# A change to a kernel

A Trainium2 kernel in Tile for eight cores. Each change is traced through the code before it is run; then its result is given, and at the end why.

## The inputs

From the reference program:

~~~python
kernel_name = 'mk_flamingo_gated_d1_seqx_r4_cf50c5'
~~~

The reference program's inputs, by name, type and shape, before any split over the cores:

~~~text
x: bfloat16 [8, 256, 512]
ctx_2048: bfloat16 [8, 256, 512]
g_xattn: bfloat16 [1]
g_ffn: bfloat16 [1]
L0_xattn_Wq: bfloat16 [512, 512]
L0_xattn_Wk: bfloat16 [128, 512]
L0_xattn_Wv: bfloat16 [128, 512]
L0_xattn_Wfc: bfloat16 [512, 512]
L0_xattn_bfc: bfloat16 [512]
L0_ffn_router_weight: bfloat16 [8, 512]
L0_ffn_sh_gate: bfloat16 [2048, 512]
L0_ffn_sh_up: bfloat16 [2048, 512]
L0_ffn_sh_down: bfloat16 [512, 2048]
L0_ffn_r_gate: bfloat16 [256, 512]
L0_ffn_r_up: bfloat16 [256, 512]
L0_ffn_r_down: bfloat16 [512, 256]
~~~

## The kernel

This version passes the check below.

~~~python
from concourse import mybir
from concourse.masks import make_identity
from concourse.replica_groups import get_cc_xor_peer_info
BF = mybir.dt.bfloat16
F32 = mybir.dt.float32
I32 = mybir.dt.int32
AF = mybir.ActivationFunctionType
OP = mybir.AluOpType
AX = mybir.AxisListType
ALL = ("core_a", "core_b", "hbm")
SHIFT = 0.14
PAD = 12
S_LO, S_HI = 1e-32, 1e34
def input_shard_spec():
    return {
        "x": (ALL, None, None),
        "ctx_2048": (ALL, None, None),
        "L0_xattn_Wfc": (ALL, None),
        "L0_ffn_sh_gate": (ALL, None),
        "L0_ffn_sh_up": (ALL, None),
        "L0_ffn_sh_down": (None, ALL),
        "L0_ffn_r_gate": (ALL, None),
        "L0_ffn_r_up": (ALL, None),
        "L0_ffn_r_down": (ALL, None),
    }
def kernel(tc, ins, outs):
    nc = tc.nc
    out = outs[0]
    from contextlib import ExitStack
    PE, ACT, DVE, POOL = mybir.EngineType.PE, mybir.EngineType.Activation, mybir.EngineType.DVE, mybir.EngineType.Pool
    with ExitStack() as ctx:
        cst = ctx.enter_context(tc.sbuf_pool(name="cst", bufs=1))
        wk = ctx.enter_context(tc.sbuf_pool(name="wk", bufs=2))
        ps = ctx.enter_context(tc.psum_pool(name="ps", bufs=1))
        def T(shape, dt, name):
            return cst.tile(shape, dt, name=name)
        def bank(tag, shape, dt=F32, bufs=1):
            return ps.tile(list(shape), dt, name=tag, tag=tag, bufs=bufs)
        SC = lambda shape=(128, 2, 512), dt=F32: bank("sc", shape, dt, bufs=2)
        GU = lambda shape=(128, 512), dt=F32: bank("gu", shape, dt, bufs=2)
        M = lambda shape=(128, 512), dt=F32: bank("m", shape, dt)
        DN = lambda shape=(128, 512), dt=F32: bank("dn", shape, dt)
        cs = lambda c: slice(c * 128, (c + 1) * 128)
        ctx.enter_context(tc.manual_schedule(engines={PE, ACT, DVE, POOL}))
        x_sb = T([128, 2, 512], BF, "x_sb")
        ctx_sb = T([128, 2, 512], BF, "ctx_sb")
        wk_sb = T([128, 512], BF, "wk_sb")
        wv_sb = T([128, 512], BF, "wv_sb")
        wq_sb = T([128, 4, 512], BF, "wq_sb")
        fc_sb = T([64, 512], BF, "fc_sb")
        g_sb = T([128, 2, 512], BF, "g_sb")
        u_sb = T([128, 2, 512], BF, "u_sb")
        d_sb = T([128, 4, 256], BF, "d_sb")
        rg_sb = T([32, 512], BF, "rg_sb")
        ru_sb = T([32, 512], BF, "ru_sb")
        rd_sb = T([64, 256], BF, "rd_sb")
        rt_sb = T([8, 512], BF, "rt_sb")
        bfc_sb = T([128, 512], BF, "bfc_sb")
        gx_sb = T([128, 2], BF, "gx_sb")
        xv = ins["x"][0].rearrange("(t p) d -> p t d", p=128)
        wqv = ins["L0_xattn_Wq"].rearrange("(b p) d -> p b d", p=128)
        gv = ins["L0_ffn_sh_gate"].rearrange("(b p) d -> p b d", p=128)
        uv = ins["L0_ffn_sh_up"].rearrange("(b p) d -> p b d", p=128)
        sp, aq = nc.sync.dma_start, nc.scalar.dma_start
        sp(out=x_sb[:, 0], in_=xv[:, 0])
        aq(out=wq_sb[:, 0:2], in_=wqv[:, 0:2])
        sp(out=wk_sb[:], in_=ins["L0_xattn_Wk"][:, :])
        aq(out=ctx_sb[:], in_=ins["ctx_2048"][0].rearrange("(t p) d -> p t d", p=128))
        sp(out=x_sb[:, 1], in_=xv[:, 1])
        sp(out=fc_sb[:], in_=ins["L0_xattn_Wfc"][:, :])
        sp(out=rg_sb[:], in_=ins["L0_ffn_r_gate"][:, :])
        sp(out=ru_sb[:], in_=ins["L0_ffn_r_up"][:, :])
        sp(out=g_sb[:, 0], in_=gv[:, 0])
        sp(out=u_sb[:, 0], in_=uv[:, 0])
        sp(out=wq_sb[:, 2:4], in_=wqv[:, 2:4])
        sp(out=wv_sb[:], in_=ins["L0_xattn_Wv"][:, :])
        sp(out=gx_sb[:, 0:1], in_=ins["g_xattn"][:].partition_broadcast(128))
        sp(out=gx_sb[:, 1:2], in_=ins["g_ffn"][:].partition_broadcast(128))
        sp(out=g_sb[:, 1], in_=gv[:, 1])
        sp(out=u_sb[:, 1], in_=uv[:, 1])
        sp(out=d_sb[:], in_=ins["L0_ffn_sh_down"].rearrange("(b p) d -> p b d", p=128))
        sp(out=rd_sb[:], in_=ins["L0_ffn_r_down"][:, :])
        sp(out=rt_sb[:], in_=ins["L0_ffn_router_weight"][:, :])
        sp(out=bfc_sb[:], in_=ins["L0_xattn_bfc"][:].partition_broadcast(128))
        wz = T([128, 512], BF, "wz")
        nc.vector.memset(wz[:].bitcast(F32), 0.0)
        mhalf = T([128, 1], F32, "mhalf")
        nc.vector.memset(mhalf[:], -0.5)
        warm = T([128, 1], F32, "warm")
        nc.scalar.activation(warm[:], mhalf[:], AF.Exp)
        ones = T([128, 128], BF, "ones")
        nc.gpsimd.memset(ones[:], 1.0)
        ident = T([128, 128], BF, "ident")
        make_identity(nc, ident[:])
        va = T([128, 2, 8, 17], BF, "va")
        nc.gpsimd.memset(va[:], 1.0)
        par = T([128, 2], F32, "par")
        for r in range(2):
            nc.vector.tensor_reduce(par[:, r:r + 1], ident[:].rearrange("p (j e) -> p j e", e=32)[:, :, 16 * r:16 * r + 16], axis=AX.XY, op=OP.add)
        wqT = T([128, 4, 4, 128], BF, "wqT")
        wkT = T([128, 4, 128], BF, "wkT")
        wvT = T([128, 4, 128], BF, "wvT")
        V, A, G = nc.vector.tensor_copy, nc.scalar.copy, nc.gpsimd.tensor_copy
        def ln_stats(src, tagp):
            st = wk.tile([128, 6], F32, name=tagp + "st")
            nc.vector.bn_stats(st[:], src)
            return ln_rest(st, tagp)
        def ln_rest(st, tagp):
            mv = wk.tile([128, 2], F32, name=tagp + "mv")
            nc.vector.bn_aggr(mv[:], st[:])
            ve = wk.tile([128, 1], F32, name=tagp + "ve")
            nc.vector.tensor_scalar(ve[:], mv[:, 1:2], 1e-5, None, op0=OP.add)
            rs = wk.tile([128, 1], F32, name=tagp + "rs")
            nc.gpsimd.tensor_tensor(rs[:], ve[:], mhalf[:], op=OP.pow)
            return mv, rs
        def ln_apply(dst, src, mv, rs):
            nc.vector.tensor_scalar(dst, src, mv[:, 0:1], rs[:], op0=OP.subtract, op1=OP.mult)
        ctxT = T([128, 4, 256], BF, "ctxT")
        xn = T([128, 2, 512], BF, "xn")
        xnT = T([128, 2, 4, 128], BF, "xnT")
        kT = T([128, 2, 256], BF, "kT")
        qT = T([128, 2, 512], BF, "qT")
        def wq_T(b, pt):
            for c in range(4):
                nc.tensor.transpose(pt[:, c, :], wq_sb[:, b, cs(c)], ident[:])
        def wq_cp(b, pt, cp):
            cp(wqT[:, :, :, 32 * b:32 * b + 32].rearrange("p c h (g d) -> p c g h d", d=16),
               pt[:].rearrange("p c (g h d) -> p c g h d", g=2, d=16))
        def T4(pt, src, cols=4):
            for c in range(cols):
                nc.tensor.transpose(pt[:, c, :], src[:, cs(c)], ident[:])
        LO, HI, FULL = slice(0, 64), slice(64, 128), slice(0, 128)
        def q_mm(t, rr, pq, hhs=range(4)):
            for hh in hhs:
                for c in range(4):
                    nc.tensor.matmul(pq[rr, cs(hh % (pq.shape[1] // 128))], wqT[:, c, hh, rr], xnT[:, t, c, :], start=(c == 0), stop=(c == 3))
        def q_cp(t, rr, pq, cp, c=slice(0, 512)):
            cp(qT[rr, t, c], pq[rr, c] if pq.shape[1] == 512 else pq[rr, :])
        def k_mm(pk, kt):
            for c in range(4):
                nc.tensor.matmul(pk[:, cs(kt)], wkT[:, c, :], ctxT[:, c, cs(kt)], start=(c == 0), stop=(c == 3))
        def k_cp(pk, r, kt):
            nc.vector.tensor_scalar(kT[:, r, cs(kt)], pk[:, cs(kt)], par[:, r:r + 1], None, op0=OP.mult)
        def heat(tile_, n):
            for _ in range(n):
                nc.tensor.matmul(tile_, ones[:], wz[:, 0:tile_.shape[-1]], start=True, stop=True)
        P = [T([128, 2, 2, 2, 4, 128], BF, f"P{s}") for s in range(2)]
        at = [T([128, 512], BF, f"at{t}") for t in range(2)]
        aT = [T([128, 4, 128], BF, f"aT{t}") for t in range(2)]
        den = T([128, 4, 16], F32, "den")
        def p2_tile(t, s, k, mT=None):
            kt, r2 = k // 2, k % 2
            sc = SC()
            for i in range(2):
                r = slice(64 * s + 32 * i, 64 * s + 32 * i + 32)
                nc.tensor.matmul(sc[:, i, :], kT[r, r2, cs(kt)], qT[r, t, :], start=True, stop=(mT is None))
                if mT is not None:
                    nc.tensor.matmul(sc[:, i, :], mT[0][r, r2, :], mT[1][r], start=False, stop=True)
            nc.scalar.activation(P[s][:, kt, r2].rearrange("p i h q -> p (i h q)"), sc[:].rearrange("p i n -> p (i n)"), AF.Exp,
                                 scale=0.25, bias=cb[:] if mT is None else 0.0)
        def av(t, s, pool=None):
            po = (pool or M)([128, 16, 17])
            for j in range(4):
                for hh in range(4):
                    for kt in range(2):
                        nc.tensor.matmul(po[:, 4 * j + hh, :], P[s][:, kt, j % 2, j // 2, hh, :], va[:, kt, 4 * s + j, :],
                                         start=(kt == 0), stop=(kt == 1))
            rc = den[:, 2 * t + s, :].rearrange("p (h o) -> p h o", o=1)
            nc.vector.reciprocal(rc, po[:, :, 16:17])
            nc.vector.tensor_tensor(at[t][:, s * 256:(s + 1) * 256].rearrange("p (h d) -> p h d", d=16),
                                    po[:, :, 0:16], rc.broadcast_to([128, 16, 16]), op=OP.mult)
        def at_T(t, s, pool, cp):
            pa = pool([128, 2, 128], BF)
            T4(pa, at[t][:, s * 256:(s + 1) * 256], 2)
            cp(aT[t][:, 2 * s:2 * s + 2, :], pa[:])
        pA = T([128, 512], BF, "pA")
        pB = T([128, 1024], BF, "pB")
        pC = T([128, 1024], BF, "pC")
        pD = T([128, 1152], BF, "pD")
        aA = T([128, 8, 512], BF, "aA")
        aB = T([128, 8, 1024], BF, "aB")
        aC = T([128, 8, 1024], BF, "aC")
        aD = T([128, 8, 1152], BF, "aD")
        rtT = T([128, 4, 8], BF, "rtT")
        def tr(groups, cps, pool=None):
            pt = (pool or GU)([128, sum(n * len(srcs) for _, srcs, n in groups)], BF)
            o = 0
            for _, srcs, n in groups:
                for sap in srcs:
                    nc.tensor.transpose(pt[:, o:o + n], sap, ident[0:n, 0:n])
                    o += n
            o = 0
            for (dst, srcs, n), cp in zip(groups, cps):
                if cp is not None:
                    cp(dst, pt[:, o:o + n * len(srcs)])
                o += n * len(srcs)
        def send(a, p):
            with tc.collective(replica_groups=[list(range(8))], shared_outs=[a[:]], sems=1) as cc:
                inc = cc.remote_dma_broadcast_einops(a[:], p[:], remote_sem=cc.sems[0], repeat="R p f -> S p R f")
                cc.wait_inc(cc.sems[0], inc, acquire=[a[:]])
        C4 = lambda t_: [t_[:, cs(c)] for c in range(4)]
        cv = lambda a, o, c, n: a[:, :, o:o + c * n].rearrange("p r (c n) -> p r c n", c=c)
        fcw = cv(aA, 0, 4, 64)
        rgw, ruw = cv(aA, 256, 4, 32), cv(aA, 384, 4, 32)
        gw = [cv(aB, 0, 4, 128), cv(aC, 0, 4, 128)]
        uw = [cv(aB, 512, 4, 128), cv(aC, 512, 4, 128)]
        dw = aD[:, :, 0:1024]
        rdw = cv(aD, 1024, 2, 64)
        rgp = T([128, 2, 4, 128], BF, "rgp")
        rup = T([128, 2, 4, 128], BF, "rup")
        x1 = T([128, 2, 512], F32, "x1")
        xn2T = T([128, 2, 4, 128], BF, "xn2T")
        tg = T([128, 2], F32, "tg")
        tgh = T([128, 1], F32, "tgh")
        bt = T([128, 512], F32, "bt")
        xb = T([128, 2, 512], F32, "xb")
        def fc_mm(t, s, pf):
            for c in (2 * s, 2 * s + 1):
                nc.tensor.matmul(pf[:], aT[t][:, c, :], fcw[:, :, c, :], start=(c == 0), stop=(c == 3))
        def chain1(t, pf):
            nc.vector.scalar_tensor_tensor(x1[:, t, :], pf[:].rearrange("p r n -> p (r n)"), tg[:, 0:1], xb[:, t, :], op0=OP.mult, op1=OP.add)
            return ln_stats(x1[:, t, :], "l2")
        def chain2(t, ln):
            xn2 = wk.tile([128, 512], BF, name="xn2")
            ln_apply(xn2[:], x1[:, t, :], *ln)
            return xn2
        def chain3(t, xn2, pool, cp=V):
            pa = pool([128, 4, 128], BF)
            T4(pa, xn2)
            cp(xn2T[:, t], pa[:])
        ys = [T([128, 8, 512], BF, f"ys{t}") for t in range(2)]
        CUTS = [(0, 256), (256, 384), (384, 512)]
        yh = [T([128, 8, 256], BF, f"yh{i}") for i in range(2)]
        hs = [[T([128, 2, 128], BF, f"h{t}{k}") for k in range(9)] for t in range(2)]
        cw = [T([128, 1], F32, f"cw{t}") for t in range(2)]
        rhs = lambda t, c: xn2T[:, t, c, :]
        def router(t):
            pl = M([128, 8])
            for c in range(4):
                nc.tensor.matmul(pl[:], rhs(t, c), rtT[:, c, :], start=(c == 0), stop=(c == 3))
            top = wk.tile([128, 8], F32, name="top")
            nc.vector.max(top[:], pl[:])
            nt = wk.tile([128, 1], F32, name="nt")
            nc.vector.tensor_scalar(nt[:], top[:, 0:1], -1.0, None, op0=OP.mult)
            e2 = wk.tile([128, 2], F32, name="e2")
            sm = wk.tile([128, 1], F32, name="sm")
            nc.scalar.activation(e2[:], top[:, 0:2], AF.Exp, bias=nt[:], accum_out=sm[:])
            def rest():
                rs = wk.tile([128, 1], F32, name="rsm")
                nc.vector.reciprocal(rs[:], sm[:])
                w2 = wk.tile([128, 2], F32, name="w2")
                nc.vector.tensor_scalar(w2[:], e2[:], rs[:], None, op0=OP.mult)
                nc.vector.tensor_reduce(cw[t][:], w2[:], axis=AX.X, op=OP.add)
                nc.vector.tensor_tensor(cw[t][:], cw[t][:], tgh[:], op=OP.mult)
            return rest
        def gu(t, k, pg):
            if k == 0:
                ws = [lambda c, w=w, q=q: w[:, q, c, :] for w in (rgp, rup) for q in range(2)]
            else:
                b, rp = (k - 1) // 4, (k - 1) % 4
                ws = [lambda c, w=w[b], r=2 * rp + i: w[:, r, c, :] for w in (gw, uw) for i in range(2)]
            for n, w in enumerate(ws):
                for c in range(4):
                    nc.tensor.matmul(pg[:, n, :], w(c), rhs(t, c), start=(c == 0), stop=(c == 3))
            th = wk.tile([128, 2, 128], F32, name="th", bufs=3)
            nc.scalar.activation(th[:], pg[:, 0:2, :], AF.Tanh, scale=0.5)
            return th, pg
        def gu2(t, k, st):
            th, pg = st
            a = wk.tile([128, 2, 128], F32, name="sa", bufs=3)
            nc.vector.scalar_tensor_tensor(a[:], th[:], 1.0, pg[:, 0:2, :], op0=OP.add, op1=OP.mult)
            nc.vector.tensor_tensor(hs[t][k][:], a[:], pg[:, 2:4, :], op=OP.mult)
        x1r = [T([128, 512], F32, f"x1r{t}") for t in range(2)]
        def dn_r(t, pd):
            for q in range(2):
                nc.tensor.matmul(pd[:], hs[t][0][:, q, :], rdw[:, :, q, :], start=(q == 0), stop=(q == 1))
            nc.vector.scalar_tensor_tensor(x1r[t][:], pd[:].rearrange("p r n -> p (r n)"), cw[t][:], x1[:, t, :], op0=OP.mult, op1=OP.add)
        def dn_s(t, k, pd):
            b, rp = (k - 1) // 4, (k - 1) % 4
            for i in range(2):
                nc.tensor.matmul(pd[:], hs[t][k][:, i, :], dw[:, 2 * rp + i, b * 512:(b + 1) * 512],
                                 start=(k == 1 and i == 0), stop=(k == 8 and i == 1))
        def dn_h(k, cut, pd):
            b, rp = (k - 1) // 4, (k - 1) % 4
            for i in range(2):
                nc.tensor.matmul(pd[:], hs[1][k][:, i, :], dw[:, 2 * rp + i, b * 512 + cut[0]:b * 512 + cut[1]],
                                 start=(k == 1 and i == 0), stop=(k == 8 and i == 1))
        def y_h(i, pd):
            b, e = CUTS[i]
            y = T([128, e - b], BF, f"yo{i}")
            nc.vector.scalar_tensor_tensor(y[:], pd[:], tgh[:], x1r[1][:, b:e], op0=OP.mult, op1=OP.add)
            return y
        def end_h(ysrc):
            n = len(CUTS)
            with tc.collective(replica_groups=[list(range(8))], shared_outs=[y[:] for y in yh], sems=n) as cc:
                for arm in tc.SwitchCoreId([POOL], n=128):
                    rank = arm.logical % 8
                    peer = get_cc_xor_peer_info(arm.logical, rank, node_id_4=arm.node_id_4)
                    for i, (b, e) in enumerate(CUTS):
                        o = b % 256
                        cc.remote_dma(yh[b // 256][:, rank, o:o + e - b], ysrc[i][:], remote_sem=cc.sems[i], pid=peer.peer_pid,
                                      routing_id=peer.peer_routing_id, dma_engine_mask=peer.peer_dma_mask)
                    if rank == 0:
                        inc = sum(bin(get_cc_xor_peer_info(arm.logical + r, r, node_id_4=arm.node_id_4).peer_dma_mask).count("1")
                                  for r in range(8))
                        for i, (b, e) in enumerate(CUTS):
                            cc.wait_inc(cc.sems[i], inc, acquire=[yh[b // 256][:]])
            for i in range(2):
                nc.sync.dma_start(out=out[:, 128:256, i * 256:(i + 1) * 256].rearrange("r p d -> p r d"), in_=yh[i][:])
        def end(t, pd):
            y = T([128, 512], BF, f"y{t}")
            nc.vector.scalar_tensor_tensor(y[:], pd[:], tgh[:], x1r[t][:], op0=OP.mult, op1=OP.add)
            send(ys[t], y)
            nc.sync.dma_start(out=out[:, t * 128:(t + 1) * 128, :].rearrange("r p d -> p r d"), in_=ys[t][:])
        G4 = (128, 4, 128)
        B4 = ([128, 4, 128], BF)
        hot = DN()
        heat(hot[:], 7)
        ln0 = ln_stats(x_sb[:, 0, :], "l1")
        q0, q1 = GU(*B4), GU(*B4)
        wq_T(0, q0)
        wq_T(1, q1)
        wq_cp(1, q1, A)
        ln_apply(xn[:, 0, :], x_sb[:, 0, :], *ln0)
        wq_cp(0, q0, V)
        px = M(*B4)
        T4(px, xn[:, 0, :])
        V(xnT[:, 0], px[:])
        pc = SC(*B4)
        T4(pc, ctx_sb[:, 0])
        A(ctxT[:, :, cs(0)], pc[:])
        pw = DN(*B4)
        T4(pw, wk_sb)
        V(wkT[:], pw[:])
        pc = SC(*B4)
        T4(pc, ctx_sb[:, 1])
        pqa, pqb = GU((128, 256)), M((128, 256))
        q_mm(0, LO, pqa, (0, 1))
        qm, km = T([128, 1], BF, "qm"), T([128, 1], BF, "km")
        nc.vector.tensor_reduce(qm[LO, :], pqa[LO, :], axis=AX.X, op=OP.max, apply_absolute_value=True)
        q_cp(0, LO, pqa, A, slice(0, 256))
        pk = DN((128, 256))
        k_mm(pk, 0)
        nc.vector.tensor_reduce(km[LO, :], pk[LO, 0:128], axis=AX.X, op=OP.max, apply_absolute_value=True)
        k_cp(pk, 0, 0)
        q_mm(0, LO, pqb, (2, 3))
        q_cp(0, LO, pqb, A, slice(256, 512))
        A(ctxT[:, :, cs(1)], pc[:])
        pcb = SC((128, 1))
        nc.tensor.matmul(pcb[:], qm[LO, :].broadcast_to([64, 128]), km[LO, :], start=True, stop=True)
        cb = T([128, 1], F32, "cb")
        nc.vector.tensor_scalar(cb[:], pcb[:], -SHIFT / 16, None, op0=OP.mult)
        k_cp(pk, 1, 0)
        q2, q3 = GU(*B4), GU(*B4)
        wq_T(2, q2)
        wq_T(3, q3)
        p2_tile(0, 0, 0)
        wq_cp(2, q2, V)
        wq_cp(3, q3, V)
        st1 = wk.tile([128, 6], F32, name="l1st")
        nc.vector.bn_stats(st1[:], x_sb[:, 1, :])
        nc.scalar.activation(tg[:], gx_sb[:], AF.Tanh)
        k_mm(pk, 1)
        p2_tile(0, 0, 1)
        k_cp(pk, 0, 1)
        k_cp(pk, 1, 1)
        ln1 = ln_rest(st1, "l1")
        pq = GU()
        q_mm(0, HI, pq, (0, 1))
        p2_tile(0, 0, 2)
        q_mm(0, HI, pq, (2, 3))
        q_cp(0, HI, pq, V)
        ln_apply(xn[:, 1, :], x_sb[:, 1, :], *ln1)
        p2_tile(0, 0, 3)
        ptA = M((128, 512), BF)
        tr([(pA[:, 0:256], C4(fc_sb), 64), (pA[:, 256:512], C4(rg_sb) + C4(ru_sb), 32)], [None, None], lambda *a: ptA)
        V(pA[:], ptA[:])
        send(aA, pA)
        nc.gpsimd.tensor_scalar(tgh[:], tg[:, 1:2], 0.5, None, op0=OP.mult)
        nc.gpsimd.tensor_scalar(bt[:], bfc_sb[:], tg[:, 0:1], None, op0=OP.mult)
        nc.gpsimd.tensor_tensor(xb[:, 0, :], x_sb[:, 0, :], bt[:], op=OP.add)
        p2_tile(0, 1, 0)
        pt = GU(*B4)
        T4(pt, wv_sb)
        V(wvT[:], pt[:])
        p2_tile(0, 1, 1)
        px = DN(*B4)
        T4(px, xn[:, 1, :])
        V(xnT[:, 1], px[:])
        pv = GU([128, 2, 128])
        for kt in range(2):
            for c in range(4):
                nc.tensor.matmul(pv[:, kt, :], ctxT[:, c, cs(kt)], wvT[:, c, :], start=(c == 0), stop=(c == 3))
        V(va[:, :, :, 0:16], pv[:].rearrange("p k (g d) -> p k g d", d=16))
        p2_tile(0, 1, 2)
        ptb = M([128, 1024], BF)
        tr([(pB[:], C4(g_sb[:, 0]) + C4(u_sb[:, 0]), 128)], [None], lambda *a: ptb)
        V(pB[:], ptb[:])
        send(aB, pB)
        p2_tile(0, 1, 3)
        av(0, 0, DN)
        av(0, 1, GU)
        for q in range(2):
            nc.gpsimd.tensor_copy(rgp[:, q].rearrange("p c (r n) -> p r c n", r=4), rgw[:, 4 * q:4 * q + 4])
            nc.gpsimd.tensor_copy(rup[:, q].rearrange("p c (r n) -> p r c n", r=4), ruw[:, 4 * q:4 * q + 4])
        pq = GU()
        at_T(0, 0, M, V)
        q_mm(1, FULL, pq)
        q_cp(1, FULL, pq, A)
        pf0 = DN((128, 8, 64))
        fc_mm(0, 0, pf0)
        at_T(0, 1, GU, V)
        p2_tile(1, 0, 0)
        fc_mm(0, 1, pf0)
        p2_tile(1, 0, 1)
        p2_tile(1, 0, 2)
        ln = chain1(0, pf0)
        ptc = M([128, 1024], BF)
        tr([(pC[:], C4(g_sb[:, 1]) + C4(u_sb[:, 1]), 128)], [A], lambda *a: ptc)
        send(aC, pC)
        nc.gpsimd.tensor_tensor(xb[:, 1, :], x_sb[:, 1, :], bt[:], op=OP.add)
        for y in yh:
            nc.gpsimd.memset(y[:].bitcast(F32), 0.0)
        p2_tile(1, 0, 3)
        xn2 = chain2(0, ln)
        ptd = GU([128, 1024], BF)
        tr([(pD[:, 0:1024], [d_sb[:, o, cs(b)] for b in range(2) for o in range(4)], 128)], [None], lambda *a: ptd)
        p2_tile(1, 1, 0)
        hot = DN()
        heat(hot[:], 1)
        chain3(0, xn2, DN)
        pte = M([128, 160], BF)
        tr([(pD[:, 1024:1152], [rd_sb[:, cs(c)] for c in range(2)], 64), (rtT[:].rearrange("p c n -> p (c n)"), C4(rt_sb), 8)], [None, None], lambda *a: pte)
        p2_tile(1, 1, 1)
        V(pD[:, 0:1024], ptd[:])
        V(pD[:, 1024:1152], pte[:, 0:128])
        V(rtT[:].rearrange("p c n -> p (c n)"), pte[:, 128:160])
        send(aD, pD)
        s0 = gu(0, 1, GU(G4))
        p2_tile(1, 1, 2)
        p2_tile(1, 1, 3)
        av(1, 0)
        s1 = gu(0, 2, GU(G4))
        gu2(0, 1, s0)
        av(1, 1)
        gu2(0, 2, s1)
        at_T(1, 0, SC, A)
        s0 = gu(0, 3, GU(G4))
        gu2(0, 3, s0)
        pf1 = DN((128, 8, 64))
        at_T(1, 1, M, A)
        fc_mm(1, 0, pf1)
        fc_mm(1, 1, pf1)
        s1 = gu(0, 4, GU(G4))
        ln = chain1(1, pf1)
        s0 = gu(0, 0, SC(G4))
        mm = T([128, 2], F32, "mm")
        nc.vector.tensor_reduce(mm[:, 0:1], den[:], axis=AX.XY, op=OP.max)
        nc.vector.tensor_reduce(mm[:, 1:2], den[:], axis=AX.XY, op=OP.min)
        b0 = T([128, 1], F32, "b0")
        nc.vector.tensor_scalar(b0[:], mm[:, 0:1], 1.0 / S_LO, None, op0=OP.is_gt)
        bad = T([128, 1], BF, "bad")
        nc.vector.scalar_tensor_tensor(bad[:], mm[:, 1:2], 1.0 / S_HI, b0[:], op0=OP.is_lt, op1=OP.add)
        gu2(0, 4, s1)
        s1 = gu(0, 5, SC(G4))
        pb = M([1, 1])
        nc.tensor.matmul(pb[:], bad[:], ones[:, 0:1], start=True, stop=True)
        gu2(0, 0, s0)
        flag = T([1, 1], I32, "flag")
        V(flag[:], pb[:])
        xn2 = chain2(1, ln)
        s0 = gu(0, 6, GU(G4))
        gu2(0, 5, s1)
        s1 = gu(0, 7, SC(G4))
        chain3(1, xn2, M, A)
        gu2(0, 6, s0)
        fv = nc.values_load(flag[0:1, 0:1], min_val=0, max_val=256)
        s0 = gu(0, 8, GU(G4))
        rest0 = router(0)
        gu2(0, 7, s1)
        s1 = gu(1, 1, SC(G4))
        rest0()
        gu2(0, 8, s0)
        s0 = gu(1, 2, GU(G4))
        gu2(1, 1, s1)
        dn_r(0, SC((128, 8, 64)))
        gu2(1, 2, s0)
        pd0 = DN()
        for k in range(1, 9):
            dn_s(0, k, pd0)
        with tc.If(fv > 0):
            Mp = T([128, 4, 128], BF, "Mp")
            nc.vector.memset(Mp[:].bitcast(F32), 0.0)
            mTs = T([128, 4, 128], BF, "mTs")
            on = T([128, 2, 128], BF, "on")
            for r2 in range(2):
                sel = wk.tile([128, 1], F32, name="sel")
                nc.vector.tensor_reduce(sel[:], ident[:].rearrange("p (j e) -> p j e", e=32)[:, :, 2 * r2:2 * r2 + 2], axis=AX.XY, op=OP.add)
                nc.vector.tensor_scalar(on[:, r2, :], ones[:], sel[:], None, op0=OP.mult)
            for t in range(2):
                for s in range(2):
                    for i in range(2):
                        for r2 in range(2):
                            r = slice(64 * s + 32 * i, 64 * s + 32 * i + 32)
                            o = 64 * s + 32 * i + 2 * r2
                            sc = SC((128, 4, 256))
                            for hh in range(4):
                                nc.tensor.matmul(sc[:, hh, :], qT[r, t, cs(hh)], kT[r, r2, :], start=True, stop=True)
                            mx = wk.tile([128, 4], F32, name="mx")
                            nc.vector.tensor_reduce(mx[:], sc[:], axis=AX.X, op=OP.max, negate=True)
                            V(Mp[:, :, o], mx[:])
                            nc.vector.tensor_tensor(Mp[:, :, o + 1], mx[:], Mp[:, :, o], op=OP.subtract)
                    pm = M([128, 4, 128], BF)
                    for hh in range(4):
                        nc.tensor.transpose(pm[:, hh, :], Mp[:, hh, :], ident[:])
                    V(mTs[:], pm[:])
                    for k in range(4):
                        p2_tile(t, s, k, (on, mTs))
                    av(t, s)
                    at_T(t, s, GU, V)
                pf = GU((128, 8, 64))
                fc_mm(t, 0, pf)
                fc_mm(t, 1, pf)
                chain3(t, chain2(t, chain1(t, pf)), M)
            router(0)()
            for k in range(9):
                gu2(0, k, gu(0, k, GU(G4)))
            dn_r(0, GU((128, 8, 64)))
            for k in range(1, 9):
                dn_s(0, k, pd0)
            for k in (1, 2):
                gu2(1, k, gu(1, k, GU(G4)))
            heat(GU()[:], PAD)
        rest1 = router(1)
        s0 = gu(1, 3, SC(G4))
        end(0, pd0)
        rest1()
        s1 = gu(1, 0, GU(G4))
        gu2(1, 3, s0)
        s0 = gu(1, 4, SC(G4))
        gu2(1, 0, s1)
        s1 = gu(1, 5, GU(G4))
        gu2(1, 4, s0)
        s0 = gu(1, 6, SC(G4))
        gu2(1, 5, s1)
        s1 = gu(1, 7, GU(G4))
        gu2(1, 6, s0)
        dn_r(1, M((128, 8, 64)))
        s0 = gu(1, 8, SC(G4))
        gu2(1, 7, s1)
        ysrc = []
        for i, (cut, pool) in enumerate(zip(CUTS, (DN, M, GU, GU))):
            pd = pool((128, cut[1] - cut[0]))
            for k in range(1, 9):
                if i == 0 and k == 8:
                    gu2(1, 8, s0)
                dn_h(k, cut, pd)
            ysrc.append(y_h(i, pd))
        end_h(ysrc)
~~~

## The check

Each version is built for the chip and then run in the instruction-level simulator with its race detector on. The run must end, and the outputs must be finite and agree with the reference within bounds. A version can fail by a data race, a semaphore race, a deadlock, NaN or inf, wrong values, a read of memory that it has not written, or a refusal by the build. The simulator fills memory that was never written with NaN and refuses most reads of bytes that still belong to an earlier tile. Tile gives a tile its slot at its first write; tiles of one tag take their slots in the order in which the code first writes them, while other ready work may be reordered; a deadlock over slots is found when the kernel is built. The race detector takes semaphore waits and drains, with what follows from them, as order. Queue order serves between TensorE's matmuls and transposes, except in the row-tile case below; on another engine it does not order a compute instruction's write after an earlier compute instruction's read, whatever the distance. It also counts as data races, when nothing orders them, two engines on one PSUM bank and 32-partition quadrant, reads included; two matmuls from different row tiles of one tiling mode into one bank and quadrant; and two Pool instructions in which different Q7 cores both read or both write the same 16 partitions, the cores being counted from each operand's start partition. A wait on an engine's compute instruction covers its earlier compute instructions. Most reads of SBUF or PSUM bytes last written under another tensor's name are refused, padding included.

## Change 1, to the kernel above

~~~diff
--- before.py
+++ after.py
@@ -160,7 +160,7 @@
                                  scale=0.25, bias=cb[:] if mT is None else 0.0)
         def av(t, s, pool=None):
             po = (pool or M)([128, 16, 17])
-            for j in range(4):
+            for j in (0, 2, 1, 3):
                 for hh in range(4):
                     for kt in range(2):
                         nc.tensor.matmul(po[:, 4 * j + hh, :], P[s][:, kt, j % 2, j // 2, hh, :], va[:, kt, 4 * s + j, :],
@@ -353,85 +353,85 @@
         k_cp(pk, 1, 0)
         q2, q3 = GU(*B4), GU(*B4)
         wq_T(2, q2)
+        nc.scalar.activation(tg[:], gx_sb[:], AF.Tanh)
+        p2_tile(0, 0, 0)
         wq_T(3, q3)
-        p2_tile(0, 0, 0)
         wq_cp(2, q2, V)
+        ptA = M((128, 512), BF)
+        tr([(pA[:, 0:256], C4(fc_sb), 64), (pA[:, 256:512], C4(rg_sb) + C4(ru_sb), 32)], [None, None], lambda *a: ptA)
+        p2_tile(0, 0, 1)
         wq_cp(3, q3, V)
-        st1 = wk.tile([128, 6], F32, name="l1st")
-        nc.vector.bn_stats(st1[:], x_sb[:, 1, :])
-        nc.scalar.activation(tg[:], gx_sb[:], AF.Tanh)
+        V(pA[:], ptA[:])
+        send(aA, pA)
         k_mm(pk, 1)
-        p2_tile(0, 0, 1)
         k_cp(pk, 0, 1)
         k_cp(pk, 1, 1)
-        ln1 = ln_rest(st1, "l1")
         pq = GU()
         q_mm(0, HI, pq, (0, 1))
         p2_tile(0, 0, 2)
         q_mm(0, HI, pq, (2, 3))
+        st1 = wk.tile([128, 6], F32, name="l1st")
+        nc.vector.bn_stats(st1[:], x_sb[:, 1, :])
         q_cp(0, HI, pq, V)
+        p2_tile(0, 0, 3)
+        ln1 = ln_rest(st1, "l1")
+        ptb = M([128, 1024], BF)
+        tr([(pB[:], C4(g_sb[:, 0]) + C4(u_sb[:, 0]), 128)], [None], lambda *a: ptb)
+        V(pB[:], ptb[:])
         ln_apply(xn[:, 1, :], x_sb[:, 1, :], *ln1)
-        p2_tile(0, 0, 3)
-        ptA = M((128, 512), BF)
-        tr([(pA[:, 0:256], C4(fc_sb), 64), (pA[:, 256:512], C4(rg_sb) + C4(ru_sb), 32)], [None, None], lambda *a: ptA)
-        V(pA[:], ptA[:])
-        send(aA, pA)
         nc.gpsimd.tensor_scalar(tgh[:], tg[:, 1:2], 0.5, None, op0=OP.mult)
         nc.gpsimd.tensor_scalar(bt[:], bfc_sb[:], tg[:, 0:1], None, op0=OP.mult)
+        send(aB, pB)
         nc.gpsimd.tensor_tensor(xb[:, 0, :], x_sb[:, 0, :], bt[:], op=OP.add)
         p2_tile(0, 1, 0)
         pt = GU(*B4)
         T4(pt, wv_sb)
         V(wvT[:], pt[:])
-        p2_tile(0, 1, 1)
         px = DN(*B4)
         T4(px, xn[:, 1, :])
         V(xnT[:, 1], px[:])
+        p2_tile(0, 1, 1)
         pv = GU([128, 2, 128])
         for kt in range(2):
             for c in range(4):
                 nc.tensor.matmul(pv[:, kt, :], ctxT[:, c, cs(kt)], wvT[:, c, :], start=(c == 0), stop=(c == 3))
         V(va[:, :, :, 0:16], pv[:].rearrange("p k (g d) -> p k g d", d=16))
         p2_tile(0, 1, 2)
-        ptb = M([128, 1024], BF)
-        tr([(pB[:], C4(g_sb[:, 0]) + C4(u_sb[:, 0]), 128)], [None], lambda *a: ptb)
-        V(pB[:], ptb[:])
-        send(aB, pB)
+        pq = GU()
+        q_mm(1, FULL, pq, (0, 1))
         p2_tile(0, 1, 3)
+        q_mm(1, FULL, pq, (2, 3))
+        q_cp(1, FULL, pq, V)
         av(0, 0, DN)
         av(0, 1, GU)
         for q in range(2):
             nc.gpsimd.tensor_copy(rgp[:, q].rearrange("p c (r n) -> p r c n", r=4), rgw[:, 4 * q:4 * q + 4])
             nc.gpsimd.tensor_copy(rup[:, q].rearrange("p c (r n) -> p r c n", r=4), ruw[:, 4 * q:4 * q + 4])
-        pq = GU()
+        p2_tile(1, 0, 0)
         at_T(0, 0, M, V)
-        q_mm(1, FULL, pq)
-        q_cp(1, FULL, pq, A)
         pf0 = DN((128, 8, 64))
+        p2_tile(1, 0, 1)
         fc_mm(0, 0, pf0)
         at_T(0, 1, GU, V)
-        p2_tile(1, 0, 0)
+        ptc = M([128, 1024], BF)
+        tr([(pC[:], C4(g_sb[:, 1]) + C4(u_sb[:, 1]), 128)], [V], lambda *a: ptc)
+        send(aC, pC)
         fc_mm(0, 1, pf0)
-        p2_tile(1, 0, 1)
+        ln = chain1(0, pf0)
         p2_tile(1, 0, 2)
-        ln = chain1(0, pf0)
-        ptc = M([128, 1024], BF)
-        tr([(pC[:], C4(g_sb[:, 1]) + C4(u_sb[:, 1]), 128)], [A], lambda *a: ptc)
-        send(aC, pC)
+        p2_tile(1, 0, 3)
         nc.gpsimd.tensor_tensor(xb[:, 1, :], x_sb[:, 1, :], bt[:], op=OP.add)
         for y in yh:
             nc.gpsimd.memset(y[:].bitcast(F32), 0.0)
-        p2_tile(1, 0, 3)
         xn2 = chain2(0, ln)
         ptd = GU([128, 1024], BF)
         tr([(pD[:, 0:1024], [d_sb[:, o, cs(b)] for b in range(2) for o in range(4)], 128)], [None], lambda *a: ptd)
-        p2_tile(1, 1, 0)
-        hot = DN()
-        heat(hot[:], 1)
-        chain3(0, xn2, DN)
         pte = M([128, 160], BF)
         tr([(pD[:, 1024:1152], [rd_sb[:, cs(c)] for c in range(2)], 64), (rtT[:].rearrange("p c n -> p (c n)"), C4(rt_sb), 8)], [None, None], lambda *a: pte)
+        p2_tile(1, 1, 0)
         p2_tile(1, 1, 1)
+        av(1, 0)
+        chain3(0, xn2, DN)
         V(pD[:, 0:1024], ptd[:])
         V(pD[:, 1024:1152], pte[:, 0:128])
         V(rtT[:].rearrange("p c n -> p (c n)"), pte[:, 128:160])
@@ -439,7 +439,6 @@
         s0 = gu(0, 1, GU(G4))
         p2_tile(1, 1, 2)
         p2_tile(1, 1, 3)
-        av(1, 0)
         s1 = gu(0, 2, GU(G4))
         gu2(0, 1, s0)
         av(1, 1)
~~~

### Trace

1. The diff, hunk by hunk.
 - `av`: `j` runs (0, 2, 1, 3); same `po`, `P[s]` and `va` indices.
 - Early block: the tanh into `tg` goes before `p2_tile(0, 0, 0)`; `wq_T(3, q3)` goes after it; `ptA`/`pA`/`send(aA, pA)` move up (tag m).
 - `st1`, `ln1`, `ptb`/`pB`/`send(aB, pB)` move (tags l1*, m).
 - `p2_tile(0, 1, 1)` follows the `xnT[:, 1]` copy; `q_mm(1, FULL, pq)` is split in two and moves before `av` (tag gu), with its copy on V.
 - `p2_tile(1, 0, *)`, `ptc` (m, copy now V), `chain1` and `send(aC, pC)` are reordered.
 - `pte` (m) moves before `p2_tile(1, 1, 0)`; `hot`/`heat` is dropped; `av(1, 0)` (m by default) moves from after `p2_tile(1, 1, 3)` to before `chain3(0, xn2, DN)`.

2. The `av` order. Trips: j=0 writes `po` rows 0–3, j=2 rows 8–11, j=1 rows 4–7, j=3 rows 12–15; all 16 are covered. Each group is two matmuls, kt 0 with start and kt 1. Does a later start harm an earlier group? It clears bits, not data, as the Trainium skill's PSUM page states, and each earlier group is already complete. Closed.

3. Early data order. `p2_tile(0, 0, 1)` has kt=0, r2=1 and needs `kT[.., 1, cs(0)]`, written by `k_cp(pk, 1, 0)` earlier. `p2_tile(0, 0, 2)` needs kt=1, written by `k_cp(pk, 0, 1)` before it. `q_mm(0, HI, ...)` needs `wqT` columns 64–127, from `wq_cp` 2 and 3, both before it. The early tanh only waits for the `gx_sb` DMAs, which wait on no ACT work. Closed.

4. Tag m (`bufs=1`), early. The order is px, pqb, ptA, ptb. ptA needs pqb's reader, the ACT copy, which is earlier. ptb needs `V(pA[:], ptA[:])`, which stands on DVE before `k_cp(pk, 0, 1)` and depends on nothing later. `V(pB[:], ptb[:])` follows at once. Closed.

5. Tag gu (`bufs=2`): q2, q3, pq, pt, pv, pq, `av(0, 1)`'s po. q3 needs pqa's readers, earlier. The second pq takes pt's slot after `V(wvT[:], pt[:])`; `av(0, 1, GU)` takes pv's after the `va` copy. Both copies precede in code. pq held across `p2_tile(0, 1, 3)` meets no other gu tile. Closed.

6. Pool order: `send(aA)`, the pow of `ln1`, tgh, bt, `send(aB)`, xb. Does a send depend on something behind it? pA needs only loads, transposes and `V(pA...)`; pB likewise. The send's internals are not printed; collectives keep the order A, B, C, D on every core.

7. Tag m, later: `at_T(0, 0, M, V)`, ptc (copied by V inside `tr`), pte, then `av(1, 0)`'s po. pte is filled by `tr(..., [None, None], lambda *a: pte)`, so that call emits no copy. Its readers are `V(pD[:, 1024:1152], pte[:, 0:128])` and `V(rtT..., pte[:, 128:160])`.

8. Where do those readers stand relative to `av(1, 0)`? New code order: pte transposes, `p2_tile(1, 1, 0)`, `p2_tile(1, 1, 1)`, `av(1, 0)`, `chain3(0, xn2, DN)`, `V(pD[:, 0:1024], ptd[:])`, then the two pte reads. `av` has `(pool or M)([128, 16, 17])` with no pool, hence M, whose single slot pte holds.

9. The chain follows. PE's first matmul into po needs the slot, so it needs both pte reads finished. Those are DVE instructions. In DVE code order `nc.vector.reciprocal(rc, po[:, :, 16:17])` and the multiply of `av(1, 0)` come before them, and both read po. `tc.manual_schedule(engines={PE, ACT, DVE, POOL})` names DVE, and the Trainium skill's TensorE page gives DVE as strict FIFO. So reciprocal waits for po, po waits for the slot, the slot waits for V(pte), and V(pte) stands behind reciprocal: a cycle.

10. Can anything break it? m has one buffer, and `chain3` between them uses DN and itself copies on V behind the reciprocal. Previously `av(1, 0)` stood after `send(aD, pD)`, past both reads. Only a scheduler that reorders DVE despite the manual schedule would avoid the cycle.

11. The remaining places: ptd (gu) is read before `gu(0, 1, GU(G4))`, harmless in itself. Removing `heat` removes only a dn tile and no consumer.

12. Forecast: the only fault found is the slot cycle of steps 8–9, the same on every core and independent of timing, so the build should report a deadlock before any simulation.

Verdict before the run: it deadlocks (chance of passing: 4 in 100).

### Result

The version deadlocked.

~~~text
concourse.bass_interp.DeadlockException: Deadlock detected!
Tile m_613 (needed by I-614, InstMatmult from kernel.py::166) is waiting for a slot of tag 'm' (without tag= or offset=, a tile's tag is its name) of pool 'ps' (bufs=1); all of that tag's slots are held by m_598.
If the tiles on a line above must be live at the same time, raise bufs= for their tag or give some of them another tag.
Core 0, ins I-615, InstMatmult from kernel.py::166 deadlocked waiting for instruction I-614, InstMatmult from kernel.py::166 to start in instruction I-615
Core 0, ins I-616, InstMatmult from kernel.py::166 deadlocked waiting for instruction I-615, InstMatmult from kernel.py::166 to start in instruction I-616
Core 0, ins I-620, InstMatmult from kernel.py::166 deadlocked waiting for instruction I-615, InstMatmult from kernels/tile_own_5
~~~

## Trying a fix

Steps 8 and 9 found it: `m_613`, needed by I-614 at line 166, is `po` of `av(1, 0)`; holder `m_598` is `pte`. I-615 and I-616 queue behind; the last line is cut. The two `pte` copies must precede `av(1, 0)` on DVE; moving them keeps it early.

~~~diff
--- before.py
+++ after.py
@@ -431,9 +431,9 @@
         p2_tile(1, 1, 0)
         p2_tile(1, 1, 1)
+        V(pD[:, 1024:1152], pte[:, 0:128])
+        V(rtT[:].rearrange("p c n -> p (c n)"), pte[:, 128:160])
         av(1, 0)
         chain3(0, xn2, DN)
         V(pD[:, 0:1024], ptd[:])
-        V(pD[:, 1024:1152], pte[:, 0:128])
-        V(rtT[:].rearrange("p c n -> p (c n)"), pte[:, 128:160])
         send(aD, pD)
         s0 = gu(0, 1, GU(G4))
~~~

Both `pte` copies need only transposes already issued on PE, so DVE can finish them and release the `m` slot before the reciprocal of `av(1, 0)`. The next `m` tile, `po` of `av(1, 1)`, follows that multiply. `ptd` keeps one `gu` slot while `gu(0, 1, GU(G4))` takes the other, and is read before `gu(0, 2, GU(G4))`. No tile or space is added. The remaining risk is a fault in the reordered early block that the build deadlock hid. Chance of passing: 90 in 100.

The patched version passed the check.

The run confirms that the patched version builds and passes with the two `pte` copies ahead of `av(1, 0)`; it was not run on a chip. The patch cures the fault and keeps all that the change set out to do. The reciprocal of `av(1, 0)` now stands behind two more DVE copies, and so behind the `pte` transposes and their loads. The run tested the early moves only together, and the code shows no other place to mend.

## Why change 1 failed

The rule that decides the case: a tile with one slot can be followed by the next tile of its tag only if its last read waits on nothing that needs the next tile. It comes from `bufs=1` for tag `m` and from DVE keeping its written order. Before the change `av(1, 0)` stood after `send(aD, pD)`, past both reads of `pte`.

On a chip. The build stops while the instructions are being ordered, so no program exists and nothing reaches a chip.

The trace in hindsight. Steps 7 to 9 decided it, and they hold. Step 6 says too much in calling the send's internals not printed: the body of `send` is printed, and its `cc.wait_inc` holds no engine; this core's later uses of the received buffer wait for the count. Step 10 left open a scheduler that would reorder DVE; the deadlock shows that none rescued this build. The patched version keeps the early sends, the split `q_mm` and the new `j` order, so the moves closed in steps 2 to 6 passed the check together. The trace named no second fault, and the run showed none.

To carry over. When a tile user moves up in a manually scheduled kernel, find the tile of its tag whose slot it takes and check that no read of that tile stands behind, on its own engine, or otherwise waits for, anything that needs the new tile. With `bufs=1`, a copy emitted separately from the transposes that fill the tile is easily left behind.
